# Passing one operand of two-input SBUF operations through a PSUM bank, with matching changes to the list scheduler, the warm-up matmuls and the tuning constants

A Trainium2 kernel in Tile, reviewed for correctness before it was run.

## The reference

~~~python
import numpy as np
import jax
import jax.numpy as jnp
def _softmax(x, axis=-1):
    return jax.nn.softmax(x, axis=axis)
def _gelu(x):
    return jax.nn.gelu(x, approximate=True)
def _silu(x):
    return jax.nn.silu(x)
def _sigmoid(x):
    return jax.nn.sigmoid(x)
def _layernorm(x, axis=-1, eps=1e-05):
    m = jnp.mean(x, axis=axis, keepdims=True)
    v = jnp.var(x, axis=axis, keepdims=True)
    return (x - m) / jnp.sqrt(v + eps)
def _scatter_add(tgt, idx, src, axis=0):
    return tgt.at[idx].add(src)
def _segment_sum(src, seg, n):
    return jax.ops.segment_sum(src, seg, n)
kernel_name = 'mk_cond_resid_d1_seqx_r4_d36b50'
def setup_inputs(seed: int=0):
    np.random.seed(seed)
    _w = jnp.asarray
    def _rec_inputs():
        import jax
        import jax.numpy as jnp
        _rk = jax.random.key(seed)
        x = -0.0005207 + 1.001 * jax.random.normal(jax.random.fold_in(_rk, 1), (8, 512, 256), jnp.float32)
        _lenS = 512 - jax.random.randint(jax.random.fold_in(_rk, 7), (8,), 0, max(1, 512 // 4) + 1, jnp.int32)
        _lenS2 = 512 - jax.random.randint(jax.random.fold_in(_rk, 8), (8,), 0, max(1, 512 // 4) + 1, jnp.int32)
        fside_Bx8_0 = jax.random.uniform(jax.random.fold_in(_rk, 11), (8, 8), jnp.float32, 0.0, 0.556406)
        condB_sharedgateprob = jax.random.uniform(jax.random.fold_in(_rk, 12), (8,), jnp.float32, 0.0, 0.794948)
        return (x, fside_Bx8_0, condB_sharedgateprob)
    x, fside_Bx8_0, condB_sharedgateprob = _rec_inputs()
    def _L0_cond_setup():
        import jax, jax.numpy as jnp
        import numpy as np
        E, B, S, D, F = (8, 2, 256, 256, 1024)
        key = jax.random.key(seed)
        ks = jax.random.split(key, 9)
        sc_d = 1.0 / np.sqrt(D)
        sc_f = 1.0 / np.sqrt(F)
        hidden_states = jax.random.normal(ks[0], (B, S, D), dtype=jnp.float32)
        gating_probs = jax.nn.softmax(jax.random.normal(ks[1], (B, E), dtype=jnp.float32), axis=-1)
        shared_gate_prob = jax.nn.sigmoid(jax.random.normal(ks[2], (B, 1), dtype=jnp.float32))
        Wg = jax.random.normal(ks[3], (E, D, F), dtype=jnp.float32) * sc_d
        Wu = jax.random.normal(ks[4], (E, D, F), dtype=jnp.float32) * sc_d
        Wd = jax.random.normal(ks[5], (E, F, D), dtype=jnp.float32) * sc_f
        Sg = jax.random.normal(ks[6], (D, F), dtype=jnp.float32) * sc_d
        Su = jax.random.normal(ks[7], (D, F), dtype=jnp.float32) * sc_d
        Sd = jax.random.normal(ks[8], (F, D), dtype=jnp.float32) * sc_f
        return {'hidden_states': hidden_states, 'gating_probs': gating_probs, 'shared_gate_prob': shared_gate_prob, 'Wg': Wg, 'Wu': Wu, 'Wd': Wd, 'Sg': Sg, 'Su': Su, 'Sd': Sd}
    _L0_cond_all = _L0_cond_setup()
    _L0_cond_in = {k: v for k, v in _L0_cond_all.items() if k in ('Wg', 'Wu', 'Wd', 'Sg', 'Su', 'Sd')}
    del _L0_cond_all
    return {'x': x, 'fside_Bx8_0': fside_Bx8_0, 'condB_sharedgateprob': condB_sharedgateprob, 'L0_cond_Wg': _L0_cond_in['Wg'], 'L0_cond_Wu': _L0_cond_in['Wu'], 'L0_cond_Wd': _L0_cond_in['Wd'], 'L0_cond_Sg': _L0_cond_in['Sg'], 'L0_cond_Su': _L0_cond_in['Su'], 'L0_cond_Sd': _L0_cond_in['Sd']}
def reference(x, fside_Bx8_0, condB_sharedgateprob, L0_cond_Wg, L0_cond_Wu, L0_cond_Wd, L0_cond_Sg, L0_cond_Su, L0_cond_Sd):
    import jax
    import jax.numpy as jnp
    def _L0_cond_ref(hidden_states, gating_probs, shared_gate_prob, Wg, Wu, Wd, Sg, Su, Sd):
        import jax, jax.numpy as jnp
        import numpy as np
        E, B, S, D, F = (8, 2, 256, 256, 1024)
        h = hidden_states
        g = jnp.einsum('bsd,edf->ebsf', h, Wg)
        u = jnp.einsum('bsd,edf->ebsf', h, Wu)
        expert_outs = jnp.einsum('ebsf,efd->ebsd', jax.nn.silu(g) * u, Wd)
        expert_output = jnp.einsum('be,ebsd->bsd', gating_probs, expert_outs)
        shared = jnp.einsum('bsf,fd->bsd', jax.nn.silu(h @ Sg) * (h @ Su), Sd)
        sg = shared_gate_prob[:, :, None]
        return (1.0 - sg) * expert_output + sg * shared
    x = x + _L0_cond_ref(x, fside_Bx8_0, condB_sharedgateprob[:, None], L0_cond_Wg, L0_cond_Wu, L0_cond_Wd, L0_cond_Sg, L0_cond_Su, L0_cond_Sd)
    return x
~~~

## The kernel before

This version passed the check below.

Parts that the change does not touch are left out, as marked.

~~~python
from contextlib import ExitStack
import heapq
import concourse.bass as bass
import concourse.tile as tile
from concourse import mybir
from concourse.bass import ts
from concourse.masks import make_identity
from concourse._compat import with_exitstack
F32 = mybir.dt.float32
AF = mybir.ActivationFunctionType
ALU = mybir.AluOpType
PSUM = bass.MemoryType.PSUM
class Buf:
    __slots__ = ("kind", "name", "slot", "ws", "rs", "refs", "first_pe", "seeded", "at", "rank")
    def __init__(self, kind, name, seeded=False, rank=None):
        self.kind, self.name, self.seeded, self.rank = kind, name, seeded, rank
        self.slot, self.ws, self.rs, self.refs = None, [], [], 0
        self.first_pe, self.at = None, None
    def __call__(self):
        return self.at
class Op:
    __slots__ = (
        "rs", "re", "n", "seq", "eng", "dur", "emit", "preds", "succs", "wait", "uses", "prio", "pe", "start",
        "end", "name", "cls", "alt", "size", "sets", "need", "nominal",
    )
class Plan:
    def __init__(self):
        self.ops, self.pe_order = [], []
        self.n = 0
    def add(self, eng, dur, emit, reads=(), writes=(), part=False, name="", cls="", prio=None,
            alt=None, size=0, sets=None, after=()):
        op = Op()
        op.seq, op.eng, op.dur, op.emit, op.name = len(self.ops), eng, dur, emit, name
        op.cls, op.alt, op.size, op.sets, op.nominal = cls, alt, size, sets, prio
        preds = set(after)
        for b in reads:
            preds.update(b.ws)
        for b in writes:
            preds.update(b.rs)
            if not part:
                preds.update(b.ws)
        preds.discard(op)
        op.start = op.end = None
        op.preds, op.succs = preds, []
        for b in reads:
            if b not in writes:
                b.rs.append(op)
        for b in writes:
            if part:
                b.ws.append(op)
            else:
                b.ws, b.rs = [op], []
        op.uses = list(dict.fromkeys([*reads, *writes]))
        for b in op.uses:
            b.refs += 1
        for p in preds:
            p.succs.append(op)
        self.ops.append(op)
        return op
PE_NS, ACT_NS, ACT_HALF = 0.858, 0.594, 0.414
DVE_NS, STT_NS, DVE_SS, DVE_SS_HALF, TURN_NS = 0.69, 0.744, 1.32, 0.84, 0.71
POOL_NS, POOL_HALF, POOL_QUARTER = 1.28, 0.758, 0.478
KNOBS = dict(
    evict=6.0, load_window=34, form_window=22, load_reserve=9, prep_reserve=1, form_reserve=4, hop=0.1,
    dma_rate=290e3, dma_before=1.4, dma_after=1.6, dma_ahead=3.0, store_lag=24, prep_lag=30, margin=0, flex=10,
)
FIFO = ("ps", "d", "u", "wd")
MOVERS = ("DMA", "DMA2")
def rank(plan):
    for n, op in enumerate(plan.pe_order):
        op.pe = n
    last = [0.0] * len(plan.ops)
    for op in plan.ops:
        at = op.pe if op.eng == "PE" else max((last[p.seq] for p in op.preds), default=-1)
        last[op.seq] = at
        for b in op.uses:
            if op.eng == "PE" and b.kind in FIFO:
# ... lines 78 to 92 left out
def schedule(plan, caps, say=None, jitter=None):
    rank(plan)
    K = KNOBS
    free = {k: list(range(n))[::-1] for k, n in caps.items()}
    clean = set()
    next_of = dict.fromkeys(FIFO, 0)
    for kind in FIFO:
        held = {b: op.prio for op in reversed(plan.ops) for b in op.uses if b.kind == kind}
        for n, b in enumerate(sorted(held, key=lambda b: held[b] if b.first_pe is None else b.first_pe)):
            b.rank = n
    heaps = {e: {} for e in ("PE", "ACT", "DVE", "POOL", *MOVERS)}
    free_at = dict.fromkeys(heaps, 0.0)
    pipe, wake = 0.0, 0.0
    left = [len(op.preds) for op in plan.ops]
    due_at = [0.0] * len(plan.ops)
    events, n_done, now, cur = [], 0, 0.0, 0
    waits = {}
    low = {k: n for k, n in caps.items()}
    pe_ready = set()
    stall = []
    def ready(op, t):
# ... lines 114 to 118 left out
    def earlier(kind, rank):
        return rank - next_of[kind] - sum(r < rank for r in got[kind])
    def can(op):
        need = {}
        for b in op.uses:
# ... lines 124 to 130 left out
        for k, n in need.items():
            spare = 0
            if k == "s":
                spare = {"load": K["load_reserve"], "form": K["form_reserve"]}.get(op.cls, 0)
                spare *= min(1.0, max(0.0, (op.prio - cur) / K["load_window"]))
                spare = K["prep_reserve"] if op.cls == "prep" and op.eng in MOVERS else spare
            if len(free[k]) < n + spare:
                return False
        if need:
            if op.cls == "load" and op.prio > cur + K["load_window"]:
                return False
            if op.cls == "prep" and op.nominal > cur:
                return False
            if op.cls == "form" and op.prio > cur + K["form_window"]:
                return False
        return True
    def start(op, eng, t):
        nonlocal pipe, cur
        for b in op.uses:
            if b.slot is None and b.kind != "dram":
                if b.kind in next_of:
                    got[b.kind].add(b.rank)
                    while next_of[b.kind] in got[b.kind]:
                        got[b.kind].discard(next_of[b.kind])
                        next_of[b.kind] += 1
                if b.kind == "ps":
                    fit = [s for s in free["ps"] if not b.seeded or s in clean]
                    if not b.seeded:
                        dirty = [s for s in fit if s not in clean]
                        fit = dirty or fit
                    b.slot = fit[0]
                    free["ps"].remove(b.slot)
                else:
                    b.slot = free[b.kind].pop()
                low[b.kind] = min(low[b.kind], len(free[b.kind]))
        if op.sets is not None:
            (clean.add if op.sets else clean.discard)([b for b in op.uses if b.kind == "ps"][0].slot)
        dur = op.alt if eng != op.eng else op.dur
        if jitter:
            dur *= jitter()
        op.start = t
        if eng in MOVERS:
            free_at[eng] = t + op.dur
            pipe = max(pipe, t + K["dma_before"]) + op.size / K["dma_rate"]
            op.end = pipe + K["dma_after"]
        else:
            free_at[eng] = t + dur
            op.end = t + dur + (0.1 if eng == "PE" else 0.0)
            heapq.heappush(events, (free_at[eng], 2, op.seq))
        if eng in MOVERS:
# ... lines 181 to 184 left out
        heapq.heappush(events, (op.end, 0, op.seq))
    def pick(eng):
        best = None
        for cls, heap in heaps[eng].items():
# ... lines 189 to 200 left out
            if one and (best is None or one < best[0]):
                best = one, heap, cls
        if best is None:
            return None
        one, heap, cls = best
        heap.remove(one)
        heapq.heapify(heap)
        return plan.ops[one[1]]
    def put(eng, op):
        if op.cls == "store":
            op.prio = min(op.need, max(op.prio, cur + K["store_lag"]))
        heapq.heappush(heaps[eng].setdefault(op.cls, []), (op.prio, op.seq))
    pe_waits = []
    while n_done < len(plan.ops):
        if not events:
            nxt = plan.pe_order[cur] if cur < len(plan.pe_order) else None
            print("STUCK at", now, "pe", cur, nxt and nxt.name, {k: len(v) for k, v in free.items()})
            if nxt:
                todo, seen = [nxt], set()
                while todo:
                    o = todo.pop()
                    if o.seq in seen:
                        continue
                    seen.add(o.seq)
                    opens = [p for p in o.preds if p.end is None]
                    if not opens:
                        print("  waits", o.eng, o.name, o.prio, o.start, [(b.kind, b.name, b.slot, b.rank) for b in o.uses], next_of)
                    todo += opens
            held = {}
# ... lines 230 to 266 left out
        while moved:
            moved = False
            for eng in ("PE", "ACT", "POOL", "DVE", *MOVERS):
                if free_at[eng] > now + 1e-9:
                    continue
                if eng == "PE":
                    if cur < len(plan.pe_order) and cur in pe_ready and can(plan.pe_order[cur]):
                        op = plan.pe_order[cur]
                        if now > free_at["PE"] + 0.02 and op.pe > 0:
                            pe_waits.append((now, now - free_at["PE"], op))
                        start(op, "PE", now)
                        moved = True
                    continue
                if eng in MOVERS and pipe > now + K["dma_ahead"]:
                    if wake < now + 1e-9:
                        wake = pipe - K["dma_ahead"] + 1e-6
                        heapq.heappush(events, (wake, 3, 0))
                    continue
                op = pick(eng)
                if eng == "DVE":
                    n = sum(len(x) for x in heaps["POOL"].values())
                    if (op is None or op.prio > cur + 3) and n >= K["flex"]:
                        flex = sorted(x for heap in heaps["POOL"].values() for x in heap if plan.ops[x[1]].alt)[:4]
                        for p, s2 in flex:
                            o = plan.ops[s2]
                            if (op is None or p < op.prio) and can(o):
                                if op is not None:
                                    put("DVE", op)
                                backlog = heaps["POOL"][o.cls]
                                backlog.remove((p, s2))
                                heapq.heapify(backlog)
                                op = o
                                break
                if op is not None:
                    start(op, eng, now)
                    moved = True
    if say:
        report(plan, pe_waits, low, now)
    return sorted(plan.ops, key=lambda o: (o.start, o.seq))
def report(plan, pe_waits, low, end):
    busy = {}
    for o in plan.ops:
        busy.setdefault(o.eng, 0.0)
        busy[o.eng] += (o.alt if False else o.end - o.start) if o.eng not in MOVERS else o.size / KNOBS["dma_rate"]
    print("end", round(end, 1), "PE ops", len(plan.pe_order), "ideal", round(len(plan.pe_order) * PE_NS, 1))
    print({k: f"{v:.0f} ({100 * v / end:.0f}%)" for k, v in busy.items()}, "least free", low)
    print("pe waits: total", round(sum(w for _, w, _ in pe_waits), 1), "n", len(pe_waits))
    waits_by(plan, pe_waits)
def waits_by(plan, pe_waits, step=100):
    out, why = {}, {}
    for t, w, op in pe_waits:
        out[op.pe // step] = out.get(op.pe // step, 0) + w
        p = max(op.preds, key=lambda q: q.end, default=None)
        key = (op.name.rstrip("0123456789_")[:8], p and (p.eng, p.name.rstrip("0123456789_")[:8], p.cls))
        why.setdefault(op.pe // step, {}).setdefault(key, [0, 0])
        why[op.pe // step][key][0] += w
        why[op.pe // step][key][1] += 1
    for k in sorted(out):
        print(k * step, round(out[k], 1), sorted(((round(v[0], 1), v[1], a) for a, v in why[k].items()), key=lambda x: -x[0])[:4])
TURN_PE, ISSUE, ISSUE_SQUARES = 0.16, 0.43, 0.66
P, S, D, NI, E = 128, 512, 256, 4, 8
NE, NB, NG = E + 1, 8, 2
CI = (0.0, 1.0, -1.0, 2.0)
CC = CI + tuple(c - 0.5 for c in CI)
PAIRS = ((1, 0), (0, 2), (3, 0), (1, 2), (3, 1), (3, 2))
ACROSS = tuple((i, NI + j) for j in range(NI) for i in range(NI))
KB256 = 256 * 1024
OCTETS = tuple(range(9))
class Builder:
    def __init__(self, plan, hw):
        self.p, self.hw = plan, hw
        self.hub, self.xform = {}, {}
        self.dram_kept = {}
        self.h, self.sums, self.opened = {}, {}, {}
        self.acc = {}
        self.raw, self.rawd, self.a2, self.ad = {}, {}, {}, {}
        self.G, self.Dn = [], []
        self.Ps, self.Ds, self.f = {}, {}, {}
        self.hx = {}
        self.hub_now, self.made, self.raw_first = {}, set(), False
    def buf(self, kind, name, seeded=False):
        return Buf(kind, name, seeded)
    def pe(self, out, w, x, start, reads, name, sets=None):
        hw = self.hw
        return self.p.add(
            "PE", PE_NS,
            lambda e: e.matmul(out(), w(), x(), start=start, stop=True, skip_group_check=not start),
            reads=[*reads, *([] if start else [out])], writes=[out], name=name,
            sets=True if start else None,
        )
    def copy(self, to, of, name, dur=ACT_NS, prio=None, cls=""):
        return self.p.add("ACT", dur, lambda e: e.copy(to(), of()), [of], [to], name=name, prio=prio, cls=cls)
    def tt(self, eng, to, a, b, op, name, dur=None, prio=None, cls=""):
        emit = lambda e: e.tensor_tensor(to(), a(), b(), op)
        reads = [x for x in (a, b)]
        if eng == "F":
            return self.p.add("POOL", POOL_NS, emit, reads, [to], name=name, prio=prio, cls=cls, alt=DVE_SS)
        if eng == "P":
            return self.p.add("POOL", POOL_NS, emit, reads, [to], name=name, prio=prio, cls=cls)
        return self.p.add("DVE", dur or DVE_NS, emit, reads, [to], name=name, prio=prio, cls=cls)
    def load(self, to, at, size, name, reads=(), part=False, view=None, prio=None, cls="load", issue=ISSUE, by="DMA"):
        v = view or (lambda t: t)
        src = at if callable(at) else (lambda: at)
        return self.p.add(
            by, issue, lambda e: e.dma_start(v(to()), src()), list(reads), [to], part=part,
            name=name, cls=cls, size=size, prio=prio,
        )
    def store(self, to, of, size, name, part=False, view=None, of_view=None, prio=None):
        v, ov = view or (lambda t: t), of_view or (lambda t: t)
        return self.p.add(
            "DMA", ISSUE, lambda e: e.dma_start(v(to()), ov(of())), [of], [to], part=part,
            name=name, cls="store", size=size, prio=prio,
        )
    def kept(self, key, shape):
        if key not in self.dram_kept:
            b = self.dram_kept[key] = Buf("dram", "k" + "_".join(str(k) for k in key))
# ... lines 383 to 397 left out
    def turn_rows(self, b, rows):
# ... lines 399 to 401 left out
        for k in (0, 1) if CC[b] == 0.0 else (1, 0):
            bank = banks[k] = self.buf("ps", f"turn{b}_{k}")
            for c in range(2):
                for t in range(2):
                    def emit(e, bank=bank, c=c, t=t, k=k, src=rows[c, k], width=P if CC[b] == 0.0 else D):
                        at = bank().rearrange("d (l t h) -> d t h l", l=4, h=32)
                        first = t * width + (k * P if width == D else 0)
# ... lines 409 to 423 left out
        return steps
    def tt1_copy(self, to, of, name):
        return self.p.add("DVE", DVE_NS, lambda e: e.tensor_copy(to(), of()), [of], [to], name=name)
    def keep_hub(self, b, hub, prio=None):
        for k, what in enumerate("vB"):
            self.store(self.kept(("x", b, what), [P, S]), hub[k], KB256, f"st x{b}{what}", prio=prio)
    def squares(self, of, b, k, q):
        if b < NI:
            return of[b].rearrange("(h c) (k q d) -> q k h c d", c=16, k=2, d=32)[q, k]
        return of[b].rearrange("(c r t) (k q d) -> q k r t c d", r=32, t=4, k=2, d=32)[q, k]
    def in_squares(self, t, b, q):
        t = t[ts(q, 32)]
        return t.rearrange("h (c d) -> h c d", d=32) if b < NI else t.rearrange("r (t c d) -> r t c d", t=4, d=32)
    def load_squares(self, to, b, k, name, prio, cls="load"):
        for q in range(4):
            self.load(
                to, (lambda b=b, k=k, q=q: self.squares(self.hw.x, b, k, q)), KB256 // 4 * 2, name, part=True,
                view=(lambda t, b=b, q=q: self.in_squares(t, b, q)), prio=prio, cls=cls, issue=ISSUE_SQUARES,
            )
    def store_squares(self, of, b, k):
        for q in range(4):
            o = Buf("dram", f"out{b}{k}{q}")
# ... lines 446 to 450 left out
    def prepare_hub(self, b, prio):
        hub = []
        for k, what in ((1, "B"), (0, "v")):
            rows = self.buf("s", f"sq{b}_{k}")
            self.load_squares(rows, b, k, f"sq{b}", prio, cls="prep")
            t = self.buf("s", f"{what}{b}")
            self.p.add("DVE", TURN_NS, lambda e, t=t, r=rows: e.transpose(t(), r()), [rows], [t],
                       name=f"turn{b}", prio=prio + 4, cls="prep")
            hub.insert(0, t)
        v, B = hub
        self.p.add(
            "DVE", DVE_SS,
            lambda e: e.scalar_tensor_tensor(v(), B(), -CC[b], v(), ALU.mult, ALU.add),
            [v, B], [v], name=f"v{b}", prio=prio + 5,
        )
        self.keep_hub(b, hub, prio + 8)
        return hub
    def hub_blocks(self, b, prio=None, cls="load"):
        out = []
        for what in "vB":
            k = self.kept(("x", b, what), [P, S])
            t = self.buf("s", f"hx{b}{what}")
            self.load(t, lambda k=k: k(), KB256, f"ld x{b}{what}", reads=[k], prio=prio, cls=cls)
            out.append(t)
        return out
    def make_forms(self, i, j, vi, Bi, vj, Bj, prio=None, hold=False, fresh_j=False):
# ... lines 477 to 503 left out
    def load_raw(self, e, f, c, keep=False, by_both=False):
# ... lines 505 to 510 left out
        for m in range(2):
            self.load(
                t, (lambda m=m: self.weights(e)[m][:, ts(f, P)].rearrange("(k p) f -> p k f", p=P)),
                KB256 // 2, f"ld w{e}_{f}", part=True, view=lambda t, m=m: part(t)[:, m],
                by=MOVERS[m if by_both else 0],
            )
        a, A = (lambda: part(t())[:, :, 0]), (lambda: part(t())[:, :, 1])
        if abs(c) == 1.0:
            op = ALU.add if c > 0 else ALU.subtract
            self.p.add("POOL", POOL_HALF, lambda e_: e_.tensor_tensor(A(), A(), a(), op), [t], [t],
                       name=f"at{e}_{f}", cls="form", alt=DVE_SS_HALF)
        elif c != 0.0:
            s = self.buf("u", f"ca{e}_{f}")
            self.p.add("ACT", ACT_HALF, lambda e_: e_.mul(s().rearrange("p (m f) -> p m f", m=2), a(), c), [t], [s],
                       name=f"ca{e}_{f}", cls="form")
            self.p.add(
                "POOL", POOL_HALF,
                lambda e_: e_.tensor_tensor(A(), s().rearrange("p (m f) -> p m f", m=2), A(), ALU.add),
                [s, t], [t], name=f"at{e}_{f}", cls="form", alt=DVE_SS_HALF,
            )
        if keep:
            self.store(self.kept(("w", e, f, c), [P, S]), t, KB256, f"st w{e}_{f}")
        return t
    def w_forms(self, key, wi, wj, d):
        part = lambda t: t().rearrange("p (m k f) -> p m k f", m=2, k=2)
        U, W = self.buf("u", f"U{key}"), self.buf("s", f"W{key}")
        u3 = lambda: U().rearrange("p (m f) -> p m f", m=2)
        w4 = lambda: W().rearrange("p (r m f) -> p r m f", r=2, m=2)
        w3 = lambda: W().rearrange("p (r f) -> p r f", r=2)
        self.p.add("POOL", POOL_HALF,
                   lambda e: e.tensor_tensor(u3(), part(wj)[:, :, 1], part(wi)[:, :, 1], ALU.subtract),
                   [wi, wj], [U], name=f"U{key}", cls="form", alt=DVE_SS_HALF)
        for r, w in ((0, wi), (1, wj)):
            self.p.add("ACT", ACT_HALF, lambda e, r=r, w=w: e.mul(w4()[:, r], part(w)[:, :, 0], d), [w], [W],
                       part=True, name=f"dW{key}", cls="form")
        self.p.add("POOL", POOL_NS,
                   lambda e: e.tensor_tensor(w3(), w3(), U().unsqueeze(1).to_broadcast([P, 2, 2 * P]), ALU.add),
                   [U, W], [W], name=f"W{key}", cls="form", alt=DVE_SS)
        return (lambda m: (lambda: u3()[:, m])), (lambda r, m: (lambda: w4()[:, r, m])), U, W
    def load_down(self, e, g):
        t = self.buf("wd", f"wd{e}_{g}")
        key = ("wd", e, g)
        v = lambda: t().rearrange("p (c d) -> p c d", c=NI)
        if key in self.dram_kept:
            k = self.dram_kept[key]
            self.load(t, lambda: k(), 2 * KB256, f"ld wd{e}_{g}", reads=[k])
            self.rawd[e, g] = t
            return
# ... lines 559 to 576 left out
    def d_forms(self, e, g, p):
# ... lines 578 to 585 left out
        else:
            raw, a2 = self.rawd[e, g], self.a2[e, g]
            rv = lambda: raw().rearrange("p (c d) -> p c d", c=NI)
            a23 = lambda: a2().rearrange("p (c d) -> p c d", c=NI)
            self.p.add("POOL", POOL_QUARTER,
                       lambda e_: e_.tensor_tensor(v()[:, 0], rv()[:, i, P:], rv()[:, j, P:], ALU.subtract),
                       [raw], [t], name=f"Ud{e}_{g}_{p}", cls="form")
            d, first = CI[i] - CI[j], True
            for c, of in ((2.0, "a2"), (1.0, "raw")):
                if d < c:
                    continue
                d -= c
                def em(e_, first=first, of=of):
                    at = v()[:, 0].unsqueeze(1).to_broadcast([P, 2, P]) if first else v()[:, 1:3]
                    a = a23()[:, lo : hi + 1 : hi - lo] if of == "a2" else rv()[:, lo : hi + 1 : hi - lo, 0:P]
                    e_.tensor_tensor(v()[:, 1:3], at, a, ALU.subtract)
                self.p.add("POOL", POOL_HALF, em, [raw if of == "raw" else a2, t], [t],
                           name=f"Wd{e}_{g}_{p}", cls="form", alt=DVE_SS_HALF)
                first = False
            self.store(self.kept(key, [P, 3 * P]), t, 3 * KB256 // 4, f"st ud{e}_{g}_{p}")
        return t, {0: (lambda: v()[:, 0]), "r": (lambda: v()[:, 1 if i == lo else 2]), "s": (lambda: v()[:, 1 if j == lo else 2])}
    def silu_and_h(self, u, m, chunk, batch, bank, plain=False):
        e = u["e"]
        if m == 0:
            s = self.buf("s", f"sg{e}_{chunk}{batch}")
            self.p.add("ACT", ACT_NS, lambda x: x.activation(s(), bank(), AF.Silu), [bank], [s], name=f"sg{e}_{chunk}{batch}")
            u["sg", chunk, batch] = s
        else:
# ... lines 614 to 697 left out
    def pair_U(self, u, p, m):
# ... lines 699 to 706 left out
        V = u["V", p][0]
# ... lines 708 to 711 left out
    def pair_W(self, u, p, m, r):
# ... lines 713 to 715 left out
        VB = u["V", p][1 + r]
# ... lines 717 to 730 left out
    def accumulate(self, key, bank, sign, name):
# ... lines 732 to 741 left out
        else:
            self.tt("V", t, t, bank, ALU.subtract, name)
    def carried(self, key, w, x, reads, name):
        full = key in self.acc
        bank = self.buf("ps", f"o{name}", seeded=full)
# ... lines 747 to 753 left out
    def down_pair(self, e, g, half, p, closing=False, differ="F"):
# ... lines 755 to 757 left out
        X = self.buf("s", f"X{e}_{g}{half}_{p}")
        self.tt(differ, X, h_ji, h_ij, ALU.subtract, f"X{e}_{g}{half}_{p}")
        A = self.buf("ps", f"A{e}_{g}{half}_{p}")
# ... lines 761 to 763 left out
        if closing:
            S_ = self.buf("ps", f"os{name}", seeded=True)
# ... lines 766 to 776 left out
    def spread_middle(self, half, p):
        i, j = PAIRS[p]
        V, d = self.acc["V", half, p], CI[i] - CI[j]
        for k, op in ((i, ALU.add), (j, ALU.subtract)):
            b = self.acc["b", half, k]
            if d == 1.0:
                self.tt("F", b, b, V, op, f"b+V{half}{p}")
            else:
                c = 1.0 / d if k == i else -1.0 / d
                self.p.add("DVE", DVE_SS, lambda e, b=b, c=c: e.scalar_tensor_tensor(
                    b(), V(), c, b(), ALU.mult, ALU.add), [V, b], [b], name=f"b+V{half}{p}")
    def down_row(self, e, g, half, i):
        raw, rows = self.rawd[e, g], self.sums[e, g, half, "rows", i]
        v = lambda: raw().rearrange("p (c d) -> p c d", c=NI)[:, i, 0:P]
        return self.carried(("b", half, i), v, rows, [raw], f"p{e}_{g}{half}_{i}")
    def down_col(self, e, g, half, i, carry):
        raw, cols = self.rawd[e, g], self.sums[e, g, half, "cols", i]
        v = lambda: raw().rearrange("p (c d) -> p c d", c=NI)[:, i, P:]
        name = f"q{e}_{g}{half}_{i}"
        if carry:
            return self.carried(("B", half, i), v, cols, [raw], name)
        bank = self.buf("ps", f"o{name}")
        op = self.pe(bank, v, cols, True, [raw, cols], name)
        self.accumulate(("B", half, i), bank, 1.0, f"B+{name}")
        return [op]
    def down_steps(self, e, g, half, order, carry, closing=(), late=False):
        out, last = [], []
        self.load_down(e, g)
        for what in order:
# ... lines 806 to 814 left out
            out += held
        out += last
        for p in closing if late else ():
            self.spread_middle(half, p)
        return out
    def upper_of(self, half, i):
        lo, up = self.acc["b", half, i], self.acc["B", half, i]
        if CI[i] != 0.0:
            self.p.add("DVE", DVE_SS, lambda e: e.scalar_tensor_tensor(
                up(), lo(), -CI[i], up(), ALU.mult, ALU.add), [lo, up], [up], name=f"up{half}{i}")
        return lo, up
    def square_back(self, half, i, prio=None):
        n = NI * half + i
        for r, t in enumerate((self.acc["b", half, i], self.acc["B", half, i])):
            y, xs = self.buf("s", f"y{n}{r}"), self.buf("s", f"xs{n}{r}")
            self.p.add("DVE", TURN_NS, lambda e, y=y, t=t: e.transpose(y(), t()), [t], [y], name=f"back{n}{r}", prio=prio)
            self.load_squares(xs, n, r, f"ld xs{n}", prio)
            self.tt("F", xs, xs, y, ALU.add, f"x+{n}{r}")
            self.store_squares(xs, n, r)
    def cross(self, e, g, half, j, of):
        ops, raw = [], self.plain_raw
        banks = [self.buf("ps", f"cross{j}{r}") for r in range(2)]
# ... lines 837 to 855 left out
    def turn_back(self, half, i, rows):
# ... lines 857 to 870 left out
        return ops
    def tail(self, e, g, half, i, j, banks, first):
        ops, raw, h = [], self.plain_raw, self.h[e, NI * g + i, NI * half + j]
        for t in range(4):
# ... lines 875 to 884 left out
    def tail_out(self, j, n, rows, banks):
        parts = ((0, 2), (2, 4)) if len(banks) == 2 else ((0, 2), (2, 3), (3, 4))
        for (lo, hi), bank in zip(parts, banks):
            def add(e, lo=lo, hi=hi, bank=bank):
                at = rows().rearrange("p (t d) -> p t d", t=4)[:, lo:hi]
                e.tensor_tensor(at, bank()[:, 0 : (hi - lo) * D].rearrange("p (t d) -> p t d", d=D), at, ALU.add)
            part = Buf("dram", f"part{n}{lo}")
            op = self.p.add("DVE", DVE_NS if hi - lo == 2 else 0.42, add, [bank, rows], [part], name=f"last{n}")
            o = Buf("dram", f"out{n}{lo}")
            def put(e, lo=lo, hi=hi):
                e.dma_start(self.hw.out[n].rearrange("(p t) d -> p t d", t=4)[:, lo:hi],
                            rows().rearrange("p (t d) -> p t d", t=4)[:, lo:hi])
            self.p.add("DMA2", ISSUE, put, [part, rows], [o], name=f"out{n}", cls="store", size=(hi - lo) * KB256 // 2)
HUB_STEPS = "Q00 Q01 P10 P11 P20 P21 Q10 Q11 Q20 Q21 P30 P31 U00".split()
OPENING = "T00 P00 P01 T01 T1 Q00 Q01 P10 P11 T2 Q10 Q11 P20 P21 T3 Q20 Q21 P30 P31 U00".split()
LATE_Q = {(0, 0): ("Q", 3, 0), (0, 1): ("Q", 3, 1)}
DOWN_INNER = (0, 1, 2, 3, 4, "p0", "q0", 5, "q1", "p1", "q2", "p2", "q3", "p3")
DOWN_ACROSS = ("p0", 0, "p1", 1, 3, "p2", 2, 4, 5, "p3", "q0", "q1", "q2", "q3")
DOWN_LAST = (0, 1, 2, "q1", "q2", "p1", "q0", "p2", "p0", "q3", "p3")
DOWN_GUEST = ("p0", "q0", 0, "p1", "q1", 1, "p2", "q2", 2, "p3", "q3", 3, 4, 5)
LAG, GAP = 11, {0: 1.9, 1: 0.55, "N": 1.6, "T": 1.0}
HUBS_AT = {(1, 1): "P0", (2, 0): "P1", (2, 1): "Q0", (3, 0): "Q1"}
def units():
    out = []
    def unit(kind, e, name, nodes, pairs, half):
        out.append(dict(kind=kind, e=e, name=name, nodes=nodes, pairs=pairs, half=half, hx={}, raw={}))
    every = {n: (n, n) for n in range(2 * NI)}
    for kind, e, *at in ORDER:
# ... lines 913 to 920 left out
BOUNCED, HELD, HOLD = tuple(range(4)), 6, 5
ORDER = (
# ... lines 923 to 926 left out
)
def tokens(u, first):
    n = len(u["pairs"])
    last = n - 1
# ... lines 931 to 958 left out
def build(hw=None):
# ... lines 960 to 963 left out
    G = []
# ... lines 965 to 1092 left out
def ending(b, u):
# ... lines 1094 to 1101 left out
    rows = {j: b.whole_rows(NI * half + j) for j in (2, 3)}
    banks = {2: [b.buf("ps", f"tail2{c}") for c in range(2)], 3: [b.buf("ps", f"tail3{c}") for c in range(3)]}
    for i, j, first in ((1, 3, True), (1, 2, True)):
        out += [(op, "T") for op in b.tail(e, g, half, i, j, banks[j], first)]
    for j in (2, 3):
        out += [(op, "T") for op in b.turn_back(half, j, rows[j])]
    for i, j in ((3, 2), (2, 3)):
        out += [(op, "T") for op in b.tail(e, g, half, i, j, banks[j], False)]
        b.tail_out(j, NI * half + j, rows[j], banks[j])
    return out
LATE = (1930, 9)
PREPARE = ((80, 140, 210, 280), 9, 650, 60)
def keep_upper(b, e):
    for which in ("rows", "cols"):
        for n in range(NI):
            t = b.sums.pop((e, 0, 1, which, n))
            b.store(b.kept((which, e, n), [P, S]), t, KB256, f"st {which}{n}")
def take_upper(b, e, sums=True):
    def bring(key):
        t = b.buf("s", "up" + "_".join(map(str, key)))
        k = b.kept(key, [P, S])
        b.load(t, lambda: k(), KB256, f"ld {key}", reads=[k])
        return t
    for which in ("rows", "cols") if sums else ():
# ... lines 1126 to 1146 left out
CAPS = {"s": 83, "u": 10, "wd": 4, "d": 6, "ps": 8}
WIDTH = {"s": S, "u": 2 * P, "wd": NI * D, "d": 3 * P, "ps": S}
# ... lines 1149 to 1164 left out
):
    nc = tc.nc
    gp, ve = nc.gpsimd, nc.vector
    const = ctx.enter_context(tc.tile_pool(name="const", bufs=1))
    pool = ctx.enter_context(tc.tile_pool(name="slots", bufs=1))
    banks = ctx.enter_context(tc.tile_pool(name="banks", bufs=1, space=PSUM))
    dram = ctx.enter_context(tc.tile_pool(name="dram", bufs=1, space=bass.MemoryType.DRAM))
# ... lines 1172 to 1174 left out
    hw.ident = const.tile([P, P], F32, name="ident")
    make_identity(nc, hw.ident)
    hw.coef = const.tile([P, NE, NB], F32, name="coef")
    hw.dram_tile = lambda shape, name: dram.tile(shape, F32, tag=name, name=name)
    slots = {
        kind: [
            (banks if kind == "ps" else pool).tile([P, WIDTH[kind]], F32, tag=f"{kind}{n}", name=f"{kind}{n}")
# ... lines 1182 to 1187 left out
    gates_in = const.tile([P, 4, n_cols * 32], F32, name="gates_in")
    gall = const.tile([P, n_cols * 32], F32, name="gall")
    rest = const.tile([P, NB], F32, name="rest")
    warm = const.tile([P, 1], F32, name="warm")
    gt = gall[:, 0 : NB * E].rearrange("p (b e) -> p b e", e=E)
    sgt = gall[:, NB * E : n_gates]
    ones = nc.const_aps.tensor(1.0, [P, S], mybir.dt.bfloat16)
    plan, _ = build(hw)
    order = schedule(plan, CAPS)
    for op in plan.ops:
        for b in op.uses:
            if b.slot is not None:
                b.at = slots[b.kind][b.slot]
    def squares(t):
        return t.rearrange("p (n c) -> p n c", c=32)
    def warm_up(first, last):
        for bank in slots["ps"][first:last]:
            nc.tensor.matmul(bank, ones[:, 0:P], ones, start=True, stop=True)
    def gates_come():
        rows = gates_in[::32, 0]
        nc.scalar.dma_start(rows[:, 0 : NB * E], gates.rearrange("b e -> (b e)").partition_broadcast(4))
        nc.scalar.dma_start(rows[:, NB * E : n_gates], shared_gate.partition_broadcast(4))
        nc.scalar.activation(warm, hw.ident[:, 0:1], AF.Silu)
    def gates_ready():
        row, column, wide = (gates_in[:, k] for k in range(3))
        ve.transpose(column, row)
        ve.tensor_copy(squares(wide), squares(column)[:, :, 0:1].to_broadcast([P, n_cols, 32]))
        ve.transpose(gall, wide)
        gp.tensor_scalar(rest, sgt, -1.0, 1.0, ALU.mult, ALU.add)
        for e in range(E):
            gp.tensor_tensor(hw.coef[:, e, :], gt[:, :, e], rest, ALU.mult)
        gp.tensor_copy(hw.coef[:, E, :], sgt)
    engines = {"PE": nc.tensor, "ACT": nc.scalar, "DVE": nc.vector, "POOL": nc.gpsimd, "DMA": nc.sync, "DMA2": nc.scalar}
    besides = [(-1.0, lambda: (ve.memset(gates_in[:, 0], 0.0), warm_up(0, 8))), (0.5, gates_come),
               (6.0, gates_ready)]
    with tc.manual_schedule():
        for op in order:
            while besides and op.start > besides[0][0]:
                besides.pop(0)[1]()
            op.emit(engines[op.eng])
_INS = [
    "x",
# ... lines 1230 to 1238 left out
_OUTS = [((8, 512, 256), "float32")]
def kernel(**inputs):
# ... lines 1241 to 1247 left out
    for name in _INS:
        a = _np.ascontiguousarray(inputs[name])
        arrays[f"in_{name}_dram"] = a
        args.append(nc.dram_tensor(f"in_{name}_dram", a.shape, _mybir.dt.from_np(a.dtype), kind="ExternalInput").ap())
    for i, (shape, dtype) in enumerate(_OUTS):
        dt = _mybir.dt.from_np(_np.dtype(dtype))
        args.append(nc.dram_tensor(f"out_{i}_dram", shape, dt, kind="ExternalOutput").ap())
# ... lines 1255 to 1260 left out
~~~

## The change

Two-input fp32 operations with both inputs in SBUF are slow on the Vector engine. The change therefore lets ScalarE copy, or scale, one input into a free PSUM bank, after which the Vector engine does the add or subtract from PSUM. The scheduler creates the copy on the fly when it moves an operation off GpSimd, and always does so for the former multiply-and-add operations. The warm-up matmuls are split into six at the start and two later, with banks ordered by first use. Costs and window constants are retuned to the new engine balance.

~~~diff
--- before.py
+++ after.py
@@ -20,19 +20,19 @@
         return self.at
 class Op:
     __slots__ = (
         "rs", "re", "n", "seq", "eng", "dur", "emit", "preds", "succs", "wait", "uses", "prio", "pe", "start",
-        "end", "name", "cls", "alt", "size", "sets", "need", "nominal",
+        "end", "name", "cls", "via", "size", "sets", "need", "nominal",
     )
 class Plan:
     def __init__(self):
         self.ops, self.pe_order = [], []
         self.n = 0
     def add(self, eng, dur, emit, reads=(), writes=(), part=False, name="", cls="", prio=None,
-            alt=None, size=0, sets=None, after=()):
+            via=None, size=0, sets=None, after=()):
         op = Op()
         op.seq, op.eng, op.dur, op.emit, op.name = len(self.ops), eng, dur, emit, name
-        op.cls, op.alt, op.size, op.sets, op.nominal = cls, alt, size, sets, prio
+        op.cls, op.via, op.size, op.sets, op.nominal = cls, via, size, sets, prio
         preds = set(after)
         for b in reads:
             preds.update(b.ws)
         for b in writes:
@@ -57,13 +57,13 @@
             p.succs.append(op)
         self.ops.append(op)
         return op
 PE_NS, ACT_NS, ACT_HALF = 0.858, 0.594, 0.414
-DVE_NS, STT_NS, DVE_SS, DVE_SS_HALF, TURN_NS = 0.69, 0.744, 1.32, 0.84, 0.71
-POOL_NS, POOL_HALF, POOL_QUARTER = 1.28, 0.758, 0.478
+DVE_NS, STT_NS, DVE_HALF, TURN_NS = 0.69, 0.744, 0.42, 0.71
+POOL_NS, POOL_HALF, POOL_QUARTER = 1.28, 0.735, 0.462
 KNOBS = dict(
-    evict=6.0, load_window=34, form_window=22, load_reserve=9, prep_reserve=1, form_reserve=4, hop=0.1,
-    dma_rate=290e3, dma_before=1.4, dma_after=1.6, dma_ahead=3.0, store_lag=24, prep_lag=30, margin=0, flex=10,
+    evict=7.0, load_window=34, form_window=22, load_reserve=9, prep_reserve=1, form_reserve=4, hop=0.12,
+    dma_rate=290e3, dma_before=1.4, dma_after=1.6, dma_ahead=3.0, store_lag=32, prep_lag=30, margin=0, flex=4, flex_ahead=3, flex_banks=2, flex_dve=1.0, flex_boost=3,
 )
 FIFO = ("ps", "d", "u", "wd")
 MOVERS = ("DMA", "DMA2")
 def rank(plan):
@@ -99,9 +99,9 @@
     for kind in FIFO:
         held = {b: op.prio for op in reversed(plan.ops) for b in op.uses if b.kind == kind}
         for n, b in enumerate(sorted(held, key=lambda b: held[b] if b.first_pe is None else b.first_pe)):
             b.rank = n
-    heaps = {e: {} for e in ("PE", "ACT", "DVE", "POOL", *MOVERS)}
+    heaps = {e: {} for e in ("PE", "ACT", "DVE", "POOL", "VIA", *MOVERS)}
     free_at = dict.fromkeys(heaps, 0.0)
     pipe, wake = 0.0, 0.0
     left = [len(op.preds) for op in plan.ops]
     due_at = [0.0] * len(plan.ops)
@@ -143,10 +143,9 @@
                 return False
             if op.cls == "form" and op.prio > cur + K["form_window"]:
                 return False
         return True
-    def start(op, eng, t):
-        nonlocal pipe, cur
+    def take(op):
         for b in op.uses:
             if b.slot is None and b.kind != "dram":
                 if b.kind in next_of:
                     got[b.kind].add(b.rank)
@@ -162,11 +161,36 @@
                     free["ps"].remove(b.slot)
                 else:
                     b.slot = free[b.kind].pop()
                 low[b.kind] = min(low[b.kind], len(free[b.kind]))
+    def by_bank(o, t):
+        of, view, shape, emit, copies, takes, *times = o.via
+        take(o)
+        bank = Buf("ps", f"via {o.name}")
+        bank.slot = ([s for s in free["ps"] if s not in clean] or free["ps"])[0]
+        free["ps"].remove(bank.slot)
+        c = Op()
+        c.seq, c.eng, c.dur, c.name, c.cls = len(plan.ops), "ACT", copies, f"via {o.name}", "via"
+        c.emit = lambda e: e.mul(shape(bank()), view(), times[0]) if times else e.copy(shape(bank()), view())
+        c.via, c.size, c.sets, c.nominal, c.need, c.prio, c.pe = None, 0, None, None, o.need, o.prio, None
+        c.preds, c.succs, c.uses = set(o.preds), [o], [of, bank]
+        o.emit, o.via = (lambda e: emit(e, shape(bank()))), None
+        o.eng, o.dur, o.prio = "DVE", takes, o.prio - K["flex_boost"]
+        o.preds.add(c)
+        o.uses.append(bank)
+        of.refs += 1
+        bank.refs = 2
+        plan.ops.append(c)
+        left.append(0)
+        due_at.append(t)
+        left[o.seq] = 1
+        start(c, "ACT", t)
+    def start(op, eng, t):
+        nonlocal pipe, cur
+        take(op)
         if op.sets is not None:
             (clean.add if op.sets else clean.discard)([b for b in op.uses if b.kind == "ps"][0].slot)
-        dur = op.alt if eng != op.eng else op.dur
+        dur = op.dur
         if jitter:
             dur *= jitter()
         op.start = t
         if eng in MOVERS:
@@ -208,9 +232,31 @@
         return plan.ops[one[1]]
     def put(eng, op):
         if op.cls == "store":
             op.prio = min(op.need, max(op.prio, cur + K["store_lag"]))
+        eng = "VIA" if eng == "DVE" and op.via else eng
         heapq.heappush(heaps[eng].setdefault(op.cls, []), (op.prio, op.seq))
+    def flexible(op, t):
+        one = pick("VIA") if len(free["ps"]) > 1 else None
+        if one is not None:
+            if op is None or one.prio < op.prio + K["flex_ahead"]:
+                return one
+            put("DVE", one)
+        if op is not None and op.prio <= cur + K["flex_ahead"]:
+            return None
+        if len(free["ps"]) < K["flex_banks"] or sum(len(x) for x in heaps["POOL"].values()) < K["flex"]:
+            return None
+        if free_at["DVE"] > t + K["flex_dve"] or sum(len(x) for x in heaps["DVE"].values()) > 1:
+            return None
+        flex = sorted(x for heap in heaps["POOL"].values() for x in heap if plan.ops[x[1]].via)[:4]
+        for p, s in flex:
+            o = plan.ops[s]
+            if (op is None or p < op.prio) and can(o):
+                backlog = heaps["POOL"][o.cls]
+                backlog.remove((p, s))
+                heapq.heapify(backlog)
+                return o
+        return None
     pe_waits = []
     while n_done < len(plan.ops):
         if not events:
             nxt = plan.pe_order[cur] if cur < len(plan.pe_order) else None
@@ -282,22 +328,16 @@
                         wake = pipe - K["dma_ahead"] + 1e-6
                         heapq.heappush(events, (wake, 3, 0))
                     continue
                 op = pick(eng)
-                if eng == "DVE":
-                    n = sum(len(x) for x in heaps["POOL"].values())
-                    if (op is None or op.prio > cur + 3) and n >= K["flex"]:
-                        flex = sorted(x for heap in heaps["POOL"].values() for x in heap if plan.ops[x[1]].alt)[:4]
-                        for p, s2 in flex:
-                            o = plan.ops[s2]
-                            if (op is None or p < op.prio) and can(o):
-                                if op is not None:
-                                    put("DVE", op)
-                                backlog = heaps["POOL"][o.cls]
-                                backlog.remove((p, s2))
-                                heapq.heapify(backlog)
-                                op = o
-                                break
+                if eng == "ACT":
+                    o = flexible(op, now)
+                    if o is not None:
+                        if op is not None:
+                            put("ACT", op)
+                        by_bank(o, now)
+                        moved = True
+                        continue
                 if op is not None:
                     start(op, eng, now)
                     moved = True
     if say:
@@ -306,9 +346,9 @@
 def report(plan, pe_waits, low, end):
     busy = {}
     for o in plan.ops:
         busy.setdefault(o.eng, 0.0)
-        busy[o.eng] += (o.alt if False else o.end - o.start) if o.eng not in MOVERS else o.size / KNOBS["dma_rate"]
+        busy[o.eng] += o.end - o.start if o.eng not in MOVERS else o.size / KNOBS["dma_rate"]
     print("end", round(end, 1), "PE ops", len(plan.pe_order), "ideal", round(len(plan.pe_order) * PE_NS, 1))
     print({k: f"{v:.0f} ({100 * v / end:.0f}%)" for k, v in busy.items()}, "least free", low)
     print("pe waits: total", round(sum(w for _, w, _ in pe_waits), 1), "n", len(pe_waits))
     waits_by(plan, pe_waits)
@@ -330,8 +370,9 @@
 CC = CI + tuple(c - 0.5 for c in CI)
 PAIRS = ((1, 0), (0, 2), (3, 0), (1, 2), (3, 1), (3, 2))
 ACROSS = tuple((i, NI + j) for j in range(NI) for i in range(NI))
 KB256 = 256 * 1024
+HALF_BANK = lambda t: t[:, 0:D].rearrange("p (m f) -> p m f", m=2)
 OCTETS = tuple(range(9))
 class Builder:
     def __init__(self, plan, hw):
         self.p, self.hw = plan, hw
@@ -359,12 +400,16 @@
     def tt(self, eng, to, a, b, op, name, dur=None, prio=None, cls=""):
         emit = lambda e: e.tensor_tensor(to(), a(), b(), op)
         reads = [x for x in (a, b)]
         if eng == "F":
-            return self.p.add("POOL", POOL_NS, emit, reads, [to], name=name, prio=prio, cls=cls, alt=DVE_SS)
+            via = (b, b, lambda t: t, lambda e, t: e.tensor_tensor(to(), a(), t, op), ACT_NS, DVE_NS)
+            return self.p.add("POOL", POOL_NS, emit, reads, [to], name=name, prio=prio, cls=cls, via=via)
         if eng == "P":
             return self.p.add("POOL", POOL_NS, emit, reads, [to], name=name, prio=prio, cls=cls)
         return self.p.add("DVE", dur or DVE_NS, emit, reads, [to], name=name, prio=prio, cls=cls)
+    def add_times(self, to, x, c, name, prio=None):
+        via = (x, x, lambda t: t, lambda e, t: e.tensor_tensor(to(), t, to(), ALU.add), ACT_NS, DVE_NS, c)
+        return self.p.add("DVE", DVE_NS, None, [to, x], [to], name=name, prio=prio, via=via)
     def load(self, to, at, size, name, reads=(), part=False, view=None, prio=None, cls="load", issue=ISSUE, by="DMA"):
         v = view or (lambda t: t)
         src = at if callable(at) else (lambda: at)
         return self.p.add(
@@ -457,13 +502,9 @@
             self.p.add("DVE", TURN_NS, lambda e, t=t, r=rows: e.transpose(t(), r()), [rows], [t],
                        name=f"turn{b}", prio=prio + 4, cls="prep")
             hub.insert(0, t)
         v, B = hub
-        self.p.add(
-            "DVE", DVE_SS,
-            lambda e: e.scalar_tensor_tensor(v(), B(), -CC[b], v(), ALU.mult, ALU.add),
-            [v, B], [v], name=f"v{b}", prio=prio + 5,
-        )
+        self.add_times(v, B, -CC[b], f"v{b}", prio + 5)
         self.keep_hub(b, hub, prio + 8)
         return hub
     def hub_blocks(self, b, prio=None, cls="load"):
         out = []
@@ -517,17 +558,20 @@
         a, A = (lambda: part(t())[:, :, 0]), (lambda: part(t())[:, :, 1])
         if abs(c) == 1.0:
             op = ALU.add if c > 0 else ALU.subtract
             self.p.add("POOL", POOL_HALF, lambda e_: e_.tensor_tensor(A(), A(), a(), op), [t], [t],
-                       name=f"at{e}_{f}", cls="form", alt=DVE_SS_HALF)
+                       name=f"at{e}_{f}", cls="form",
+                       via=(t, a, HALF_BANK, lambda e_, x: e_.tensor_tensor(A(), A(), x, op), ACT_HALF, DVE_HALF))
         elif c != 0.0:
             s = self.buf("u", f"ca{e}_{f}")
             self.p.add("ACT", ACT_HALF, lambda e_: e_.mul(s().rearrange("p (m f) -> p m f", m=2), a(), c), [t], [s],
                        name=f"ca{e}_{f}", cls="form")
             self.p.add(
                 "POOL", POOL_HALF,
                 lambda e_: e_.tensor_tensor(A(), s().rearrange("p (m f) -> p m f", m=2), A(), ALU.add),
-                [s, t], [t], name=f"at{e}_{f}", cls="form", alt=DVE_SS_HALF,
+                [s, t], [t], name=f"at{e}_{f}", cls="form",
+                via=(s, lambda: s().rearrange("p (m f) -> p m f", m=2), HALF_BANK,
+                     lambda e_, x: e_.tensor_tensor(A(), x, A(), ALU.add), ACT_HALF, DVE_HALF),
             )
         if keep:
             self.store(self.kept(("w", e, f, c), [P, S]), t, KB256, f"st w{e}_{f}")
         return t
@@ -538,15 +582,19 @@
         w4 = lambda: W().rearrange("p (r m f) -> p r m f", r=2, m=2)
         w3 = lambda: W().rearrange("p (r f) -> p r f", r=2)
         self.p.add("POOL", POOL_HALF,
                    lambda e: e.tensor_tensor(u3(), part(wj)[:, :, 1], part(wi)[:, :, 1], ALU.subtract),
-                   [wi, wj], [U], name=f"U{key}", cls="form", alt=DVE_SS_HALF)
+                   [wi, wj], [U], name=f"U{key}", cls="form",
+                   via=(wi, lambda: part(wi)[:, :, 1], HALF_BANK,
+                        lambda e, x: e.tensor_tensor(u3(), part(wj)[:, :, 1], x, ALU.subtract), ACT_HALF, DVE_HALF))
         for r, w in ((0, wi), (1, wj)):
             self.p.add("ACT", ACT_HALF, lambda e, r=r, w=w: e.mul(w4()[:, r], part(w)[:, :, 0], d), [w], [W],
                        part=True, name=f"dW{key}", cls="form")
         self.p.add("POOL", POOL_NS,
                    lambda e: e.tensor_tensor(w3(), w3(), U().unsqueeze(1).to_broadcast([P, 2, 2 * P]), ALU.add),
-                   [U, W], [W], name=f"W{key}", cls="form", alt=DVE_SS)
+                   [U, W], [W], name=f"W{key}", cls="form",
+                   via=(W, w3, lambda t: t.rearrange("p (r f) -> p r f", r=2), lambda e, x: e.tensor_tensor(
+                       w3(), x, U().unsqueeze(1).to_broadcast([P, 2, 2 * P]), ALU.add), ACT_NS, DVE_NS))
         return (lambda m: (lambda: u3()[:, m])), (lambda r, m: (lambda: w4()[:, r, m])), U, W
     def load_down(self, e, g):
         t = self.buf("wd", f"wd{e}_{g}")
         key = ("wd", e, g)
@@ -594,14 +642,16 @@
             for c, of in ((2.0, "a2"), (1.0, "raw")):
                 if d < c:
                     continue
                 d -= c
-                def em(e_, first=first, of=of):
+                def two(of=of):
+                    return a23()[:, lo : hi + 1 : hi - lo] if of == "a2" else rv()[:, lo : hi + 1 : hi - lo, 0:P]
+                def em(e_, a=None, first=first, two=two):
                     at = v()[:, 0].unsqueeze(1).to_broadcast([P, 2, P]) if first else v()[:, 1:3]
-                    a = a23()[:, lo : hi + 1 : hi - lo] if of == "a2" else rv()[:, lo : hi + 1 : hi - lo, 0:P]
-                    e_.tensor_tensor(v()[:, 1:3], at, a, ALU.subtract)
-                self.p.add("POOL", POOL_HALF, em, [raw if of == "raw" else a2, t], [t],
-                           name=f"Wd{e}_{g}_{p}", cls="form", alt=DVE_SS_HALF)
+                    e_.tensor_tensor(v()[:, 1:3], at, two() if a is None else a, ALU.subtract)
+                source = raw if of == "raw" else a2
+                self.p.add("POOL", POOL_HALF, em, [source, t], [t], name=f"Wd{e}_{g}_{p}", cls="form",
+                           via=(source, two, HALF_BANK, em, ACT_HALF, DVE_HALF))
                 first = False
             self.store(self.kept(key, [P, 3 * P]), t, 3 * KB256 // 4, f"st ud{e}_{g}_{p}")
         return t, {0: (lambda: v()[:, 0]), "r": (lambda: v()[:, 1 if i == lo else 2]), "s": (lambda: v()[:, 1 if j == lo else 2])}
     def silu_and_h(self, u, m, chunk, batch, bank, plain=False):
@@ -782,10 +832,9 @@
             if d == 1.0:
                 self.tt("F", b, b, V, op, f"b+V{half}{p}")
             else:
                 c = 1.0 / d if k == i else -1.0 / d
-                self.p.add("DVE", DVE_SS, lambda e, b=b, c=c: e.scalar_tensor_tensor(
-                    b(), V(), c, b(), ALU.mult, ALU.add), [V, b], [b], name=f"b+V{half}{p}")
+                self.add_times(b, V, c, f"b+V{half}{p}")
     def down_row(self, e, g, half, i):
         raw, rows = self.rawd[e, g], self.sums[e, g, half, "rows", i]
         v = lambda: raw().rearrange("p (c d) -> p c d", c=NI)[:, i, 0:P]
         return self.carried(("b", half, i), v, rows, [raw], f"p{e}_{g}{half}_{i}")
@@ -819,10 +868,9 @@
         return out
     def upper_of(self, half, i):
         lo, up = self.acc["b", half, i], self.acc["B", half, i]
         if CI[i] != 0.0:
-            self.p.add("DVE", DVE_SS, lambda e: e.scalar_tensor_tensor(
-                up(), lo(), -CI[i], up(), ALU.mult, ALU.add), [lo, up], [up], name=f"up{half}{i}")
+            self.add_times(up, lo, -CI[i], f"up{half}{i}")
         return lo, up
     def square_back(self, half, i, prio=None):
         n = NI * half + i
         for r, t in enumerate((self.acc["b", half, i], self.acc["B", half, i])):
@@ -901,9 +949,9 @@
 DOWN_INNER = (0, 1, 2, 3, 4, "p0", "q0", 5, "q1", "p1", "q2", "p2", "q3", "p3")
 DOWN_ACROSS = ("p0", 0, "p1", 1, 3, "p2", 2, 4, 5, "p3", "q0", "q1", "q2", "q3")
 DOWN_LAST = (0, 1, 2, "q1", "q2", "p1", "q0", "p2", "p0", "q3", "p3")
 DOWN_GUEST = ("p0", "q0", 0, "p1", "q1", 1, "p2", "q2", 2, "p3", "q3", 3, 4, 5)
-LAG, GAP = 11, {0: 1.9, 1: 0.55, "N": 1.6, "T": 1.0}
+LAG, GAP = 11, {0: 1.9, 1: 0.62, "N": 1.6, "T": 1.0}
 HUBS_AT = {(1, 1): "P0", (2, 0): "P1", (2, 1): "Q0", (3, 0): "Q1"}
 def units():
     out = []
     def unit(kind, e, name, nodes, pairs, half):
@@ -1108,10 +1156,10 @@
     for i, j in ((3, 2), (2, 3)):
         out += [(op, "T") for op in b.tail(e, g, half, i, j, banks[j], False)]
         b.tail_out(j, NI * half + j, rows[j], banks[j])
     return out
-LATE = (1930, 9)
-PREPARE = ((80, 140, 210, 280), 9, 650, 60)
+LATE = (1950, 8)
+PREPARE = ((80, 130, 210, 290), 9, 700, 50)
 def keep_upper(b, e):
     for which in ("rows", "cols"):
         for n in range(NI):
             t = b.sums.pop((e, 0, 1, which, n))
@@ -1199,11 +1247,13 @@
             if b.slot is not None:
                 b.at = slots[b.kind][b.slot]
     def squares(t):
         return t.rearrange("p (n c) -> p n c", c=32)
-    def warm_up(first, last):
-        for bank in slots["ps"][first:last]:
-            nc.tensor.matmul(bank, ones[:, 0:P], ones, start=True, stop=True)
+    taken = {b.slot: op.start for op in reversed(order) for b in op.uses if b.kind == "ps"}
+    cold = sorted(slots["ps"], key=lambda t: taken[slots["ps"].index(t)])
+    def warm_up(count):
+        for _ in range(count):
+            nc.tensor.matmul(cold.pop(0), ones[:, 0:P], ones, start=True, stop=True)
     def gates_come():
         rows = gates_in[::32, 0]
         nc.scalar.dma_start(rows[:, 0 : NB * E], gates.rearrange("b e -> (b e)").partition_broadcast(4))
         nc.scalar.dma_start(rows[:, NB * E : n_gates], shared_gate.partition_broadcast(4))
@@ -1217,10 +1267,10 @@
         for e in range(E):
             gp.tensor_tensor(hw.coef[:, e, :], gt[:, :, e], rest, ALU.mult)
         gp.tensor_copy(hw.coef[:, E, :], sgt)
     engines = {"PE": nc.tensor, "ACT": nc.scalar, "DVE": nc.vector, "POOL": nc.gpsimd, "DMA": nc.sync, "DMA2": nc.scalar}
-    besides = [(-1.0, lambda: (ve.memset(gates_in[:, 0], 0.0), warm_up(0, 8))), (0.5, gates_come),
-               (6.0, gates_ready)]
+    besides = [(-1.0, lambda: (ve.memset(gates_in[:, 0], 0.0), warm_up(6))), (0.5, gates_come),
+               (4.2, lambda: warm_up(2)), (6.0, gates_ready)]
     with tc.manual_schedule():
         for op in order:
             while besides and op.start > besides[0][0]:
                 besides.pop(0)[1]()
~~~

## The check

The check is the build for the chip, then a run in the instruction-level simulator with its race detector on. The run must end, and the outputs must be finite and agree with the reference within bounds. The ways it can end:

A. it passes
B. a data race: two accesses to the same memory (SBUF, PSUM or DRAM) that nothing orders, a PSUM bank conflict among them
C. a semaphore race: a wait that different increments can meet, or an increment or clear that is not ordered with a wait and can change what the wait sees
D. deadlock or hang: instructions wait on each other for ever, whether the build finds the cycle, the simulator stops, or the run times out
E. NaN or inf turns up in an output or on the way
F. wrong values: finite, but they differ from the reference by more than the check allows
G. a read of memory that was never written or still holds another tile's data, or an access out of bounds
H. the build refuses the kernel: no space, an operand or instruction that the hardware rules do not allow, or a check of the builder such as low-precision accumulation
I. the chip stops the program with an error

## The review, before the run

**Added copy `c` against its operation `o`.** `by_bank` runs only for an operation taken from a ready heap, so every writer of `of` has ended. In each `via` tuple `of` is among the operation's reads: `b` in `tt`, `x` in `add_times`, `t` or `s` in `load_raw`, `wi` and `W` in `w_forms`, `source` in `d_forms`. Later writers of `of` depend on `o`, and `o` starts after `c` because of `c.succs = [o]` and `left[o.seq] = 1`. Emission is sorted by start, so the copy precedes its consumer in program order, and Tile derives the semaphores from that order. In-place cases such as `W` copy the old value first.

**Lifetimes.** `of.refs += 1` covers the copy's extra use. `bank.refs = 2` covers `c` and `o`, and `o.uses.append(bank)` makes `o` release it. `take(o)` reserves the output before the copy; the second `take` in `start` finds slots already set. `c` is in `plan.ops`, so `bank.at` is filled. `left` and `due_at` grow by one with `plan.ops`, so `c.seq` indexes them correctly.

**PSUM written-bits.** The Trainium skill's PSUM page says ScalarE and VectorE writes neither set nor clear the bits. A via bank therefore leaves `clean` true to the hardware, and seeded accumulation sees the same bits as before. `by_bank` also prefers banks outside `clean`. A half-bank copy is read back through the same `HALF_BANK` view, so nothing unwritten is read.

**Bank supply.** A via bank has no FIFO rank. The `VIA` path demands `len(free["ps"]) > 1`, and the other path demands `flex_banks=2`, so one bank always remains. The borrowed bank waits only for one copy and one DVE operation. `add_times` has no fallback and `emit` None, but `put` sends it to `VIA`, and only `by_bank` takes it out, setting `emit`. A stall would need seven banks held by work that itself waits for such an operation. The ending's `tail2` and `tail3` hold five.

**Warm-up.** This place deserves the least trust, since these matmuls are outside the plan. `warm_up(2)` after 4.2 would destroy data if `cold[6]` or `cold[7]` were already in use. A 256 KiB load ends in the model at about 1.4 + 0.9 + 1.6 = 3.9 µs. The opening is `T00 P00`, and `T00` has one bank. `P00` must wait for its copy out. At most about two banks are taken by 4.2, and `taken` holds the earliest start per slot because it walks `reversed(order)`. Taking `fit[0]` while freed slots go to the end should rotate through all eight, so no key is missing. Six plus two pops equals eight banks.

**Gates.** `hw.coef` is also outside the plan. `gates_ready` still comes at 6.0, and products cannot reach the gate multiply before then, given transposes near 4 µs, copies out and 0.858 µs matmuls.

**Algebra.** `add_times(v, B, -CC[b])`, `add_times(b, V, c)` and `add_times(up, lo, -CI[i])` equal the old multiply-then-add forms, all in fp32. Subtraction order is kept in `U`, in `Wd` and in `tt`. The default arguments of `two` and `em` bind the loop variables.

**Shapes and operand rules.** `HALF_BANK` gives [128, 2, 128], which matches `a()`, `part(wi)[:, :, 1]` and `two()`. The `W` view is [128, 2, 256]. Each DVE operation has one PSUM input and one SBUF input, within the VectorE limit on the skill's PSUM page. All writes to PSUM are fp32. GpSimd still never sees PSUM, because `o.eng` becomes DVE together with the new `emit`.

**Names.** `alt`, `DVE_SS` and `DVE_SS_HALF` are gone from all lines shown. A leftover use in the omitted lines would stop the build at once. `slots["ps"].index(t)` relies on ordinary tile equality.

Chances: A 0.87, B 0.02, C 0.005, D 0.02, E 0.01, F 0.04, G 0.01, H 0.02, I 0.005.

Forecast: A

## The result

The version passed the check. It also gave the right result on a Trainium2 chip.

## Which parts matter

Each of these was run through the same check:

- the change without its part at lines 905 to 1222 (from `LAG, GAP = 11, {0: 1.9, 1: 0.55, "N": 1.6, "T": 1.0}`) of the kernel before: passed the check

## Why

The change holds because a new operation created in the middle of scheduling is entered into the counts and lists that the printed parts of the scheduler and the emission order use.

**Order of copy and consumer.** In `by_bank`, `c.succs` is `[o]`, `left[o.seq] = 1` and `o.preds.add(c)`. The DVE operation therefore starts after the ScalarE copy ends. Emission is `sorted(plan.ops, key=lambda o: (o.start, o.seq))`, so the copy is written first and Tile derives the wait. `left.append(0)` and `due_at.append(t)` keep the lists in step with `c.seq`. Without `left[o.seq] = 1`, the finished copy would lower a count that was already zero.

**Lifetimes.** The copy reads a buffer whose uses were counted at planning time, so `of.refs += 1` is needed. `bank.refs = 2` covers the copy's write and the DVE read. With `bank.refs = 1`, the bank could be given away after the copy, and an operation emitted in between could overwrite the operand. That could give finite wrong values. `take(o)` also reserves the result's slot before the copy is issued.

**PSUM banks.** The Trainium skill's PSUM page states that ScalarE and VectorE writes do not change the written bits. Leaving `clean` alone in `by_bank` is therefore right, and later seeded accumulation finds the bits that `clean` records. `len(free["ps"]) > 1` and `flex_banks=2` mean that taking a via bank always leaves at least one free. The version completed the check, so this plan did not get stuck for want of a bank.

**Late-bound names in `d_forms`.** The emits run long after planning. `def two(of=of)` and `first=first, two=two` freeze each pass's source. For pair `(3, 2)`, the difference is 2.0 - (-1.0) = 3.0, so both passes run, first with `"a2"` and then with `"raw"`. Without `of=of`, both would read `raw` and the form would be wrong but finite.

**Arithmetic.** `add_times` scales `x` into the bank and adds the old `to`, which is the former multiply and add. In `w_forms`, the subtraction keeps `part(wj)` first and the bank second. Swapping them would flip the sign of `U`. `HALF_BANK` gives [128, 2, 128] for both the write and the read, so no unwritten column is read.

**Warm-up matmuls.** They lie outside the plan. `cold` is sorted by `taken`, and `taken` walks `reversed(order)`, so each slot keeps its earliest start. The two late matmuls go to the two banks taken last, and 6 + 2 = 8 pops use the list up. With the banks in plain index order, a late matmul could land on a bank already holding data.

The run without the part from `LAG, GAP` through the `besides` list passed as well. That part holds the `GAP`, `LATE` and `PREPARE` values and the split warm-up. The rest of the change therefore does not need those values or the split to pass this check.

**What the evidence does not settle.** The reverse part, the split warm-up on the old scheduler, was not run. No slip described above was run. The printed code omits most of the completion handling, so how `refs` and `left` fall is inferred from their use. The margin at 4.2 µs and the smallest number of free banks were not printed. No measured duration is shown, so any gain in speed is open.

## On a chip

A simulator pass alone leaves open whether real engine timing and the PSUM state at start-up would give the same numbers. Here the result states that the version gave the right result on a Trainium2 chip, which closes that for the run made. Other runs and the speed rest on nothing shown.

## The review in hindsight

The forecast was right. The step that decided it was following the inserted copy through the scheduler's counts: `left[o.seq] = 1`, `of.refs += 1`, `bank.refs = 2` and the sorted emission. Together these answer the ordering and reuse dangers of a borrowed bank, as far as the printed code shows. The check of the default arguments in `two` and `em`, and of the operand order in `U`, `Wd` and `tt`, covered another route to wrong values.

The warm-up was named as the place of least trust. The run without that part passed too, and so did the full version, so nothing went wrong there.

One argument there was weaker than the rest. It said that taking `fit[0]` "should rotate through all eight". The key function `taken[slots["ps"].index(t)]` needs every bank to appear in the plan, and the review did not count that. The build that passed shows that no key was missing. The estimate of about two banks in use by 4.2 was likewise made from the model's times and was not read from a schedule.

## What to carry to other kernels

When a scheduler creates an operation on the fly, check every count it must enter: predecessor counts, per-operation lists, uses of its source, uses of its scratch buffer, and its place in emission order. When a PSUM bank is borrowed for ScalarE or VectorE data, check that the record of written bits is left alone, since those writes do not change the bits. For instructions emitted outside the plan, compare their place in program order with the first planned use of the same memory.
